# A change to a kernel

A Trainium2 kernel in raw Bass. Each change is traced through the code before it is run; then its result is given, and at the end why.

## The inputs

From the reference program:

~~~python
kernel_name = 'mk_decoder_postln_d2_seqx_r4_f333b7'
~~~

The reference program's inputs, by name, type and shape:

~~~text
x: float32 [4, 512, 512]
ctx_1024: float32 [4, 512, 256]
fside_BxSx2_0: float32 [4, 512, 2]
L0_attn_Wq: float32 [512, 512]
L0_attn_bq: float32 [512]
L0_attn_Wk: float32 [512, 512]
L0_attn_bk: float32 [512]
L0_attn_Wv: float32 [512, 512]
L0_attn_bv: float32 [512]
L0_attn_Wo: float32 [512, 512]
L0_attn_bo: float32 [512]
L0_xattn_Wq: float32 [128, 256]
L0_xattn_bq: float32 [128]
L0_xattn_Wk: float32 [128, 256]
L0_xattn_bk: float32 [128]
L0_ffn_down_w: float32 [512, 256]
L0_ffn_down_b: float32 [256]
L0_ffn_up_w: float32 [256, 512]
L0_ffn_up_b: float32 [512]
L0_ffn_router_w: float32 [512, 8]
L0_ffn_router_b: float32 [8]
L0_ffn_shared_w1: float32 [256, 256]
L0_ffn_shared_b1: float32 [256]
L0_ffn_shared_w2: float32 [256, 256]
L0_ffn_shared_b2: float32 [256]
L0_ffn_core_w: float32 [512, 512]
L0_ffn_core_b: float32 [512]
L0_ffn_e0_w1: float32 [256, 256]
L0_ffn_e0_b1: float32 [256]
L0_ffn_e0_w2: float32 [256, 256]
L0_ffn_e0_b2: float32 [256]
L0_ffn_e1_w1: float32 [256, 512]
L0_ffn_e1_b1: float32 [512]
L0_ffn_e1_w2: float32 [512, 256]
L0_ffn_e1_b2: float32 [256]
L0_ffn_e2_w1: float32 [256, 768]
L0_ffn_e2_b1: float32 [768]
L0_ffn_e2_w2: float32 [768, 256]
L0_ffn_e2_b2: float32 [256]
L0_ffn_e3_w1: float32 [256, 1024]
L0_ffn_e3_b1: float32 [1024]
L0_ffn_e3_w2: float32 [1024, 256]
L0_ffn_e3_b2: float32 [256]
L0_ffn_e4_w1: float32 [256, 256]
L0_ffn_e4_b1: float32 [256]
L0_ffn_e4_w2: float32 [256, 256]
L0_ffn_e4_b2: float32 [256]
L0_ffn_e5_w1: float32 [256, 512]
L0_ffn_e5_b1: float32 [512]
L0_ffn_e5_w2: float32 [512, 256]
L0_ffn_e5_b2: float32 [256]
L0_ffn_e6_w1: float32 [256, 768]
L0_ffn_e6_b1: float32 [768]
L0_ffn_e6_w2: float32 [768, 256]
L0_ffn_e6_b2: float32 [256]
L0_ffn_e7_w1: float32 [256, 1024]
L0_ffn_e7_b1: float32 [1024]
L0_ffn_e7_w2: float32 [1024, 256]
L0_ffn_e7_b2: float32 [256]
L1_attn_Wqkv: float32 [512, 3072]
L1_attn_Wo: float32 [2048, 512]
L1_xattn_Wq: float32 [512, 512]
L1_xattn_Wkv: float32 [256, 1024]
L1_xattn_Wout: float32 [512, 512]
L1_xattn_bout: float32 [512]
L1_ffn_w_gate: float32 [2048, 512]
L1_ffn_w_up: float32 [2048, 512]
L1_ffn_w_down: float32 [512, 2048]
~~~

## The kernel

This version passes the check below. Parts that the changes do not touch are left out, as marked.

~~~python
from contextlib import ExitStack
import concourse.bass as bass
import numpy as np
from concourse import mybir
F32 = mybir.dt.float32
F32R = mybir.dt.float32r
BF16 = mybir.dt.bfloat16
I32 = mybir.dt.int32
ACT = mybir.ActivationFunctionType
ALU = mybir.AluOpType
AX = mybir.AxisListType
P = 128
B, S, D = 4, 512, 512
NT = S // P
KD = D // P
CTX_D = 256
KC = CTX_D // P
# ... lines 18 to 23 left out
    def sb(name, shape, dtype=F32):
        return ctx.enter_context(nc.sbuf_tensor(f"{stage}_{name}", shape, dtype))
    def sem(name):
        return ctx.enter_context(nc.semaphore(f"{stage}_{name}"))
# ... lines 28 to 31 left out
    def __init__(self, sem, name, size=2):
        self.full, self.free, self.size = sem(f"{name}_full"), sem(f"{name}_free"), size
# ... lines 34 to 66 left out
        last = pe.transpose(bank[:, c * P:(c + 1) * P], rows[:, c * P:(c + 1) * P], ident)
# ... lines 68 to 70 left out
def setup(nc, m):
    with ExitStack() as ctx:
        _, sem = allocator(nc, ctx, "setup")
        made = m.setup_made = sem("made")
# ... lines 75 to 82 left out
def self_attention_0(nc, m, x, Wq, bq, Wk, bk, Wv, bv, Wo, bo, packed, a):
    HEADS, HD = 8, 64
# ... lines 85 to 94 left out
    PARTS = 2 * KD
    X0, Q0, F0 = 0, NT, NT + TILES
    SC, TA, TV, MM = F0 + NT, TILES // 2, TILES // 2, 3 * KD + 2 * GROUPS + NT
    with ExitStack() as ctx:
        sb, sem = allocator(nc, ctx, "a0")
# ... lines 100 to 102 left out
        x_rows, x_cols = sb("x_rows", [P, NT, D]), sb("x_cols", [P, KD, S])
# ... lines 104 to 137 left out
        def _(pe):
            for ring in (s.sc, s.ta, s.tv, s.mm):
                pe.sem_inc(ring.free, ring.size)
            with pe.Fori(0, B) as b:
# ... lines 142 to 162 left out
                for i in range(TILES + FEATS_LAG + 1):
# ... lines 164 to 181 left out
                    if 0 <= g < GROUPS and at in PACE:
# ... lines 183 to 188 left out
                        for k in range(GROUP):
                            h = g * GROUP + k
                            last = pe.matmul(mm[n % 2][k * HD:(k + 1) * HD, :], v_rows[:, c, h * HD:(h + 1) * HD],
                                             turned[h % TURNED][:, c, :], start=c == 0, stop=c == NT - 1,
                                             tile_position=(0, k * HD))
# ... lines 194 to 214 left out
        def _(act):
            with act.Fori(0, B) as b:
# ... lines 217 to 219 left out
                for g in range(PARTS):
# ... lines 221 to 223 left out
                    act.copy(high[:, g % 2, :], whole[:, g % 2, :]).then_inc(s.high_ready, 1)
                    for u in range(2):
                        for half in range(2 if g >= KD else 1):
                            to = k_high if g >= KD else q_parts
                            last = act.copy(to[half * HD:(half + 1) * HD, 2 * (g % KD) + u, :], whole[u * HD:(u + 1) * HD, g % 2, :])
                    last.then_inc(s.high_done, 1)
                for i in range(TILES + TA_LAG):
# ... lines 231 to 240 left out
                    if n >= 0 and n % 2 == 0:
# ... lines 242 to 245 left out
                        act.copy(turned[h % TURNED][:, :, j * P:(j + 1) * P], blocks_of(ta[0], NT)).then_inc(s.ta.free, 1)
                for j in range(NT):
                    act.wait_ge(s.sc.full, b * SC + F0 + j + 1)
                    act.copy(feats_t[:, :, j * P:(j + 1) * P], blocks_of(sc[j], KD)).then_inc(s.sc.free, 1)
        @block.vector
        def _(dve):
            with dve.Fori(0, B) as b:
                for g in range(3 * KD):
                    c = g % KD
                    if 1 <= g <= PARTS:
                        dve.wait_ge(s.high_ready, b * PARTS + g)
                        for u in range(2):
                            rows, head = slice(u * HD, (u + 1) * HD), 2 * ((g - 1) % KD) + u
# ... lines 259 to 314 left out
def cross_attention_0(nc, m, ctx_in, Wq, bq, Wk, bk, next_w, packed, a):
# ... lines 316 to 318 left out
    with ExitStack() as ctx:
        sb, sem = allocator(nc, ctx, "x0")
# ... lines 321 to 323 left out
        x_rows, x_cols = sb("x_rows", [P, NT, D]), sb("x_cols", [P, KD, S])
# ... lines 325 to 327 left out
        zeros, zeros_made = sb("zeros", [P, LATENT]), sem("zeros_made")
# ... lines 329 to 347 left out
        def _(pe):
# ... lines 349 to 354 left out
            with pe.Fori(0, B) as b:
                pe.wait_ge(s.c_loaded, b * 16 + 16)
                for j in range(NT):
                    pe.wait_ge(s.ta.free, b * TA + TA0 + j + 1)
                    turn_tile(pe, ta[(TA0 + j) % 2], c_rows[:, j, :], m.ident[:], KC).then_inc(s.ta.full, 1)
# ... lines 360 to 366 left out
                for j in range(NT):
                    n = TA0 + NT + j
                    pe.wait_ge(s.ta.free, b * TA + n + 1)
                    turn_tile(pe, ta[n % 2], x_rows[:, j, :], m.ident[:], KD).then_inc(s.ta.full, 1)
# ... lines 371 to 375 left out
                for i in range(NT):
                    pe.wait_ge(s.probs_ready, b * NT + i + 1)
                    if i % 2 == 0:
                        n = TA0 + 2 * NT + i // 2
                        pe.wait_ge(s.ta.free, b * TA + n + 1)
                        turn_tile(pe, ta[n % 2], probs[:, i, :], m.ident[:], NT).then_inc(s.ta.full, 1)
                    else:
                        pe.wait_ge(s.tv.free, b * TV + i // 2 + 1)
                        turn_tile(pe, tv[i // 2], probs[:, i, :], m.ident[:], NT).then_inc(s.tv.full, 1)
# ... lines 385 to 394 left out
        def _(act):
            act.wait_ge(s.ta.full, 1)
            act.copy(w_cols[:].rearrange("p n k d -> p (n k d)"), ta[0]).then_inc(s.ta.free, 1)
            with act.Fori(0, B) as b:
                for j in range(NT):
                    act.wait_ge(s.ta.full, b * TA + TA0 + j + 1)
                    act.copy(c_cols[:, :, j * P:(j + 1) * P], blocks_of(ta[(TA0 + j) % 2], KC)).then_inc(s.ta.free, 1)
                for j in range(NT):
                    n = TA0 + NT + j
                    act.wait_ge(s.ta.full, b * TA + n + 1)
                    act.copy(x_cols[:, :, j * P:(j + 1) * P], blocks_of(ta[n % 2], KD)).then_inc(s.ta.free, 1)
# ... lines 406 to 409 left out
                for i in range(0, NT, 2):
                    n = TA0 + 2 * NT + i // 2
                    act.wait_ge(s.ta.full, b * TA + n + 1)
                    act.copy(probs_t[:, :, i * P:(i + 1) * P], blocks_of(ta[n % 2], NT)).then_inc(s.ta.free, 1)
        @block.vector
        def _(dve):
            with dve.Fori(0, B) as b:
# ... lines 417 to 431 left out
                    dve.wait_ge(s.tv.full, b * TV + i // 2 + 1)
                    dve.tensor_copy(probs_t[:, :, i * P:(i + 1) * P], blocks_of(tv[i // 2], NT)).then_inc(s.tv.free, 1)
# ... lines 434 to 447 stand in the diff
COST_LAMBDA = 1e-07
CHUNKS = [h // P for h in HID]
CHUNK0 = [sum(CHUNKS[:e]) for e in range(EXPERTS + 1)]
CHOSEN = CHUNK0[EXPERTS]
ALL = CHOSEN + KL
# ... lines 453 to 456 left out
SPARE = (TOP_K * B * S + EXPERTS * (TOKENS - 1)) // TOKENS
TILES = SPARE + 1
def most_items():
    items, tiles = sum(PAIRS), SPARE - EXPERTS
    for length in sorted(PAIRS, reverse=True):
        more = min(tiles, B * S // TOKENS - 1)
        items, tiles = items + more * length, tiles - more
    return items
ITEMS = most_items()
FIRST = KL * LATENT
PACKED = 2 * FIRST + KL
class Packed:
    def __init__(self, nc, ctx):
        self.items = nc.dram_tensor("moe_items", (PAIR0[EXPERTS], P, PACKED), F32, kind="Internal").ap()
# ... lines 471 to 473 left out
ITEM_LOADS = 3 * sum(PAIRS) * 16
def pack_experts(pool, packed, a):
    for e in range(EXPERTS):
        for n in range(PAIRS[e]):
            to, at = packed.items[PAIR0[e] + n], slice(n * 2 * P, (n + 1) * 2 * P)
            half = KL * LATENT
            pool.dma_start(to[:, 0:half].rearrange("p (k n) -> p k n", k=KL), chunked(a[f"L0_ffn_e{e}_w1"][:, at])) \
                .then_inc(packed.items_in, 16)
            pool.dma_start(to[:, half:2 * half].rearrange("p (c n) -> p c n", c=2), chunked(a[f"L0_ffn_e{e}_w2"][at, :])) \
                .then_inc(packed.items_in, 16)
            pool.dma_start(to[:, 2 * half:PACKED], columns(a[f"L0_ffn_e{e}_b1"][at]), allow_slow_non_contiguous=True) \
                .then_inc(packed.items_in, 16)
# ... lines 486 to 492 stand in the diff
    w.up_b, w.core_b, w.router_b = sb("up_b", [P, D]), sb("core_b", [P, D]), sb("router_b", [P, EXPERTS])
    w.loaded = sem("loaded")
    w.loads = 0
    return w
def load_moe_weights(pool, w, a):
    def of(name):
        return a[f"L0_ffn_{name}"]
# ... lines 500 to 506 stand in the diff
        load(to[:], of(name).partition_broadcast(P))
    load(w.down_b[:], columns(of("down_b")), allow_slow_non_contiguous=True)
    load(w.b1[:, CHOSEN:], columns(of("shared_b1")), allow_slow_non_contiguous=True)
    for e in range(EXPERTS):
        at = slice(CHUNK0[e], CHUNK0[e] + CHUNKS[e])
        load(w.w2[:, at, :], chunked(of(f"e{e}_w2")))
        load(w.b1[:, at], columns(of(f"e{e}_b1")), allow_slow_non_contiguous=True)
        load(w.b2[e:e + 1, :], of(f"e{e}_b2").partition_broadcast(1))
def numbered(keys):
    return {key: n for n, key in enumerate(keys)}
def mixture_of_experts(nc, m, w, packed, a):
    SHARED_WEIGHT = 0.1
    COST = [float(np.float32(COST_LAMBDA) * np.float32(2 * LATENT * h)) for h in HID]
    ROUND = 1.5 * 2.0 ** 23
    T = B * NT
    HALVES = NT // 2
    ROWS = KL * TOKENS
    TURN = [SPARE] + list(range(SPARE))
    AHEAD, SLOTS, RETURNED = 4, 3, 8
# ... lines 526 to 532 stand in the diff
    mm_at = numbered([key for b in range(B) for key in [("wide", b - 1, c) for c in range(KL) if b > 0]
                      + [("down", b, g) for g in range(KL)] + [("shared", b - 1, h) for h in range(HALVES) if b > 0]]
                     + [("core", 0), ("core", 1)] + [("wide", B - 1, c) for c in range(KL)] + [("core", 2), ("core", 3)]
                     + [("shared", B - 1, h) for h in range(HALVES)] + [("core", t) for t in range(EARLY, T)]
                     + [("item", i) for i in range(ITEMS)] + [("up", t) for t in range(T)])
    with ExitStack() as ctx:
        sb, sem = allocator(nc, ctx, "moe")
        acc = sb("acc", [P, TILES, ROWS])
# ... lines 541 to 561 stand in the diff
        counts = [sb(f"counts_{i}", [P, PAD + T, EXPERTS]) for i in range(2)]
        chosen = prob
        one = sb("one", [P, 8, T])
        top, total, p1, p2, e2, g1, g2, den = (one[:, i, :] for i in range(8))
        pos, index = sb("pos", [P, 2, T]), sb("index", [P, 2, T], I32)
# ... lines 567 to 571 left out
        within, past, step = sb("within", [P, EXPERTS]), sb("past", [P, EXPERTS]), sb("step", [P, 2, EXPERTS])
        item_no, item_f = sb("item_no", [P, 1], I32), sb("item_f", [P, 1])
        which_f, which = sb("which_f", [P, 2]), sb("which", [P, 2], I32)
# ... lines 575 to 580 stand in the diff
        s.scattered, s.acc_clear, s.stored = sem("scattered"), sem("acc_clear"), sem("stored")
        s.first_in, s.second_in = [sem(f"first_in_{i}") for i in range(SLOTS)], [sem(f"second_in_{i}") for i in range(SLOTS)]
        s.rows_in = [sem(f"rows_in_{i}") for i in range(AHEAD)]
# ... lines 584 to 588 left out
        for ring, (first_bank, banks, at) in enumerate(((0, 2, hc_at), (2, 2, lg_at), (4, 4, mm_at))):
            for key, n in at.items():
                place[key], fills[key] = (first_bank + n % banks, n // banks), (s.full[ring], n + 1)
        def bank(key):
            return m.banks[place[key][0]]
        def filled(key):
            return fills[key]
        def room(key):
            i, use = place[key]
            return s.free[i], use + 1
        def emptied(key):
            i, use = place[key]
            return s.free[i], use + 2
        def full(key):
            return fills[key][0]
        def free(key):
            return s.free[place[key][0]]
# ... lines 606 to 608 left out
        def _(sp):
            sp.sem_clear(m.setup_made)
            sp.sem_clear(m.spent)
            def load_item(i):
                pair = sp.value_load(which[i:i + 1, 1:2], min_val=0, max_val=PAIR0[EXPERTS] - 1)
                source = packed.items[bass.ds(pair, 1)].rearrange("o p n -> p (o n)")
                if i >= SLOTS:
                    sp.wait_ge(*filled(("hidden", i - SLOTS)))
                sp.dma_start(item[:, i % SLOTS, 0:FIRST], source[:, 0:FIRST]).then_inc(s.first_in[i % SLOTS], 16)
                if i >= SLOTS:
                    sp.wait_ge(*filled(("item", i - SLOTS)))
                sp.dma_start(item[:, i % SLOTS, FIRST:], source[:, FIRST:]).then_inc(s.second_in[i % SLOTS], 16)
            def load_rows(n):
                if n >= AHEAD:
                    sp.wait_ge(*emptied(("turn", n - AHEAD)))
# ... lines 624 to 626 left out
            def store_tile(t):
                sp.wait_ge(*emptied(("item", min((t + 1) * max(PAIRS), ITEMS) - 1)))
# ... lines 629 to 634 left out
            sp.wait_ge(s.scattered, TOP_K * T * 16)
# ... lines 636 to 648 left out
        def _(pe):
# ... lines 650 to 652 left out
            def turn_x(b):
                for j in range(NT):
                    pe.wait_ge(*room(("x", b, j)))
                    turn_tile(pe, bank(("x", b, j)), m.x_tok[:, b * NT + j, :], m.ident[:], KD).then_inc(full(("x", b, j)), 1)
            def route_and_down(b):
# ... lines 658 to 664 stand in the diff
                    for k in range(KD):
                        last = pe.matmul(bank(("down", b, g)), w.down[:, k, g * P:(g + 1) * P], x_cols[:, k, :],
                                         start=k == 0, stop=k == KD - 1)
# ... lines 668 to 676 stand in the diff
                    pe.wait_ge(*emptied(("down", b, g)))
                for h in range(HALVES):
                    pe.wait_ge(*room(("rows", b, h)))
                    for j in range(2):
                        for g in range(KL):
                            tokens = slice((2 * h + j) * P, (2 * h + j + 1) * P)
                            last = pe.transpose(bank(("rows", b, h))[:, j * LATENT + g * P:j * LATENT + (g + 1) * P],
                                                gh_cols[:, g, tokens], m.ident[:])
                    last.then_inc(full(("rows", b, h)), 1)
            def shared_in(b):
                for c in range(KL):
                    pe.wait_ge(*room(("wide", b, c)))
# ... lines 689 to 691 left out
                    last.then_inc(full(("wide", b, c)), 1)
            def shared_out(b):
                for c in range(KL):
                    pe.wait_ge(*emptied(("wide", b, c)))
                for h in range(HALVES):
                    pe.wait_ge(*room(("shared", b, h)))
# ... lines 698 to 703 left out
            def core(t):
                b, j = divmod(t, NT)
                pe.wait_ge(*emptied(("x", b, j)))
                pe.wait_ge(*room(("core", t)))
                for k in range(KD):
                    last = pe.matmul(bank(("core", t)), gx[:, b, k, j * P:(j + 1) * P], w.core[:, k, :], start=k == 0, stop=k == KD - 1)
                last.then_inc(full(("core", t)), 1)
# ... lines 711 to 718 left out
            turn_hidden(B - 1)
            core(0)
# ... lines 721 to 727 stand in the diff
            pe.matmul(bank("rank")[:, 0:T * EXPERTS], below[:], chosen[:].rearrange("p t e -> p (t e)"),
                      start=False, stop=True, skip_group_check=True).then_inc(full("rank"), 1)
            core(2)
            core(3)
            shared_out(B - 1)
# ... lines 733 to 764 stand in the diff
                for k in range(KL):
                    for j in range(SUB):
                        last = pe.transpose(bank(("turn", n))[:, k * TOKENS + j * P:k * TOKENS + (j + 1) * P],
                                            rows_in[:, n % AHEAD, j * LATENT + k * P:j * LATENT + (k + 1) * P], m.ident[:])
                last.then_inc(full(("turn", n)), 1)
            def hidden(i):
                weight = item[:, i % SLOTS, 0:KL * LATENT].rearrange("p (k n) -> p k n", k=KL)
                pe.wait_ge(s.first_in[i % SLOTS], (i // SLOTS + 1) * 16)
                pe.wait_ge(s.x_now_ready, i + 1)
                pe.wait_ge(*room(("hidden", i)))
# ... lines 775 to 778 left out
                last.then_inc(full(("hidden", i)), 1)
            def output(i):
                weight = item[:, i % SLOTS, KL * LATENT:2 * KL * LATENT].rearrange("p (c n) -> p c n", c=2)
                pe.wait_ge(s.second_in[i % SLOTS], (i // SLOTS + 1) * 16)
                pe.wait_ge(*emptied(("hidden", i)))
                pe.wait_ge(*room(("item", i)))
# ... lines 785 to 789 left out
                last.then_inc(full(("item", i)), 1)
# ... lines 791 to 793 left out
            for i in range(ITEMS):
                if i + AHEAD < TILES:
                    turn_rows(i + AHEAD)
                if i + 1 < ITEMS:
                    hidden(i + 1)
                output(i)
            for t in range(T):
                pe.wait_ge(s.returned_used, (t + 1) * TOP_K)
                pe.wait_ge(*room(("sums", t)))
                turn_tile(pe, bank(("sums", t)), base[:, t, :], m.ident[:], KL).then_inc(full(("sums", t)), 1)
                pe.wait_ge(*emptied(("sums", t)))
                pe.wait_ge(*room(("up", t)))
                for k in range(KL):
                    last = pe.matmul(bank(("up", t)), acc_cols[:, t % 2, k * P:(k + 1) * P], w.up[:, k, :], start=k == 0, stop=k == KL - 1)
                last.then_inc(full(("up", t)), 1)
# ... lines 809 to 815 stand in the diff
            def copy_rows(b):
                for h in range(HALVES):
                    act.wait_ge(*filled(("rows", b, h)))
                    act.copy(gh_rows[:, b * NT + 2 * h:b * NT + 2 * h + 2, :].rearrange("p j d -> p (j d)"), bank(("rows", b, h))) \
                       .then_inc(free(("rows", b, h)), 1)
            def shared_in(b):
                for c in range(KL):
                    act.wait_ge(*filled(("wide", b, c)))
                    if c == 0 and b > 0:
                        act.wait_ge(*filled(("shared", b - 1, HALVES - 1)))
                    act.activation(wide[:, c, :], bank(("wide", b, c)), ACT.Gelu, bias=w.b1[:, CHOSEN + c:CHOSEN + c + 1]).then_inc(free(("wide", b, c)), 1)
            for b in range(B):
# ... lines 828 to 834 left out
                for g in range(KL):
                    act.wait_ge(*filled(("down", b, g)))
                    act.activation(gh_cols[:, g, :], bank(("down", b, g)), ACT.Gelu, bias=w.down_b[:, g:g + 1]).then_inc(free(("down", b, g)), 1)
            copy_rows(B - 1)
            act.wait_ge(s.logit_ready, 1)
            act.activation(prob[:], logit[:], ACT.Exp).then_inc(s.exp_ready, 1)
# ... lines 841 to 851 stand in the diff
                if i >= 2:
                    act.wait_ge(*filled(("hidden", i - 2)))
                act.wait_ge(*emptied(("turn", min(i + 1, TILES - 1))))
                tile = act.value_load(which[i:i + 1, 0:1], min_val=0, max_val=SPARE)
                act.copy(x_now[:, i % 2, :], turned[:, bass.ds(tile, 1), :].rearrange("p o n -> p (o n)")).then_inc(s.x_now_ready, 1)
# ... lines 857 to 859 left out
            for i in range(ITEMS):
                act.wait_ge(s.second_in[i % SLOTS], (i // SLOTS + 1) * 16)
                act.wait_ge(*filled(("hidden", i)))
                if i >= 2:
                    act.wait_ge(*filled(("item", i - 2)))
                for c in range(2):
                    last = act.activation(hid[:, i % 2, c * TOKENS:(c + 1) * TOKENS], bank(("hidden", i))[:, c * TOKENS:(c + 1) * TOKENS],
                                          ACT.Gelu, bias=item[:, i % SLOTS, PACKED - KL + c:PACKED - KL + c + 1])
                last.then_inc(free(("hidden", i)), 1)
                if i + 2 < ITEMS:
                    take_tile(i + 2)
            for t in range(T):
                act.wait_ge(*filled(("sums", t)))
                if t >= 2:
                    act.wait_ge(*filled(("up", t - 2)))
                act.copy(acc_cols[:, t % 2, 0:LATENT], bank(("sums", t))[:, 0:LATENT]).then_inc(free(("sums", t)), 1)
        @block.vector
        def _(dve):
# ... lines 878 to 884 stand in the diff
                    at = b * NT + 2 * h
                    dve.scalar_tensor_tensor(base[:, at:at + 2, :], bank(("shared", b, h)).rearrange("p (j d) -> p j d", j=2), SHARED_WEIGHT,
                                             w.shared_b2[:].unsqueeze(1).to_broadcast([P, 2, LATENT]), ALU.mult, ALU.add).then_inc(free(("shared", b, h)), 1)
            def add_core(t):
                x = m.x_tok[:, t, :]
                dve.wait_ge(*filled(("core", t)))
                dve.tensor_tensor(x, bank(("core", t)), x, ALU.add).then_inc(free(("core", t)), 1)
            for b in range(B):
                for j in range(NT):
                    dve.wait_ge(*filled(("x", b, j)))
                    if b > 0 and j == 0:
# ... lines 896 to 902 stand in the diff
                                  ALU.add).then_inc(free(("logits", b)), 1)
                if b > 0:
                    add_shared(b - 1)
            dve.drain()
            dve.tensor_tensor(logit[:], logit[:], cost[:].unsqueeze(1).to_broadcast([P, T, EXPERTS]), ALU.subtract)
# ... lines 908 to 910 left out
            dve.tensor_tensor(logit[:], logit[:], per_tile(top), ALU.subtract).then_inc(s.logit_ready, 1)
# ... lines 912 to 920 left out
            dve.wait_ge(*filled(("down", B - 1, KL - 1)))
# ... lines 922 to 938 left out
            dve.tensor_tensor(den, p2, p1, ALU.subtract).then_inc(s.gap_ready, 1)
# ... lines 940 to 942 left out
            for n, shift in enumerate((1, 2, 4, 8)):
                dve.drain()
                at, to = counts[n % 2], counts[1 - n % 2]
# ... lines 946 to 960 left out
            for n, shift in enumerate((1, 2, 4)):
                dve.drain()
                at, to = scan[n % 2], scan[1 - n % 2]
# ... lines 964 to 970 left out
            dve.tensor_tensor(place_of[:], bank("rank")[:, 0:T * EXPERTS].rearrange("p (t e) -> p t e", t=T),
                              first_row[:].unsqueeze(1).to_broadcast([P, T, EXPERTS]), ALU.add).then_inc(free("rank"), 1)
# ... lines 973 to 1022 left out
            dve.tensor_tensor(sel2[:], sel2[:], per_tile(g2), ALU.mult)
            dve.drain()
            dve.tensor_tensor(gate[:], sel1[:], sel2[:], ALU.add).then_inc(s.gate_ready, 1)
# ... lines 1026 to 1036 stand in the diff
                    dve.wait_ge(*filled(("base", b, h)))
                    dve.tensor_tensor(base[:, at:at + 2, :], bank(("base", b, h)).rearrange("p (j d) -> p j d", j=2), base[:, at:at + 2, :],
                                      ALU.add).then_inc(free(("base", b, h)), 1)
            def keep_turned(n):
                dve.wait_ge(*filled(("turn", n)))
                dve.tensor_copy(turned[:, TURN[n], :], bank(("turn", n))).then_inc(free(("turn", n)), 1)
            dve.wait_ge(s.which_ready, 1)
            for n in range(AHEAD):
                keep_turned(n)
            for i in range(ITEMS):
# ... lines 1047 to 1049 left out
                to = acc[:, bass.ds(tile, 1), :].rearrange("p o n -> p (o n)")
                dve.wait_ge(s.acc_clear, min(i + 2, TILES))
                dve.wait_ge(*filled(("item", i)))
                dve.drain()
                dve.tensor_tensor(to, bank(("item", i)), to, ALU.add).then_inc(free(("item", i)), 1)
# ... lines 1055 to 1061 left out
            def finish(t):
                b, j = divmod(t, NT)
                x = m.x_tok[:, t, :]
                dve.wait_ge(*filled(("up", t)))
                dve.tensor_tensor(x, bank(("up", t)), x, ALU.add).then_inc(free(("up", t)), 1)
# ... lines 1067 to 1071 left out
            def normalise(b):
                st = norm[b % 2]
                dve.wait_ge(s.rstd_ready, b + 1)
                for j in range(NT):
                    x = m.x_tok[:, b * NT + j, :]
                    dve.tensor_scalar(x, x, st.mean_var[:, j, 0:1], st.rstd[:, j:j + 1], ALU.subtract, ALU.mult)
            dve.wait_ge(s.x_biased, B)
            for t in range(T + 2 * LATER):
                if t < T:
                    combine(t)
                if LATER <= t < T + LATER:
                    finish(t - LATER)
                if t >= 2 * LATER and (t - 2 * LATER) % NT == NT - 1:
# ... lines 1085 to 1091 stand in the diff
                pool.memset(length[:, e:e + 1], float(PAIRS[e]))
                pool.memset(inverse[:, e:e + 1], 1.0 / PAIRS[e])
                pool.memset(middle[:, e:e + 1], (PAIRS[e] - 1) / (2.0 * PAIRS[e]))
                pool.memset(pair0[:, e:e + 1], float(PAIR0[e]))
            for i in range(2):
                pool.memset(counts[i][:, 0:PAD, :], 0.0)
                pool.memset(scan[i][:, :, 0:4], 0.0)
# ... lines 1099 to 1105 stand in the diff
                               pattern=[[1, P]], channel_multiplier=-1).then_inc(s.made, 1)
            pool.wait_ge(packed.cleared, 16)
            pool.wait_ge(s.index_ready, 1)
            pool.wait_ge(*emptied(("rows", B - 1, HALVES - 1)))
            for t in range(T):
# ... lines 1111 to 1113 left out
            pool.wait_ge(*emptied(("core", T - 1)))
            pool.wait_ge(s.scattered, TOP_K * T * 16)
            for n in range(TILES):
                pool.memset(acc[:, TURN[n], :], 0.0).then_inc(s.acc_clear, 1)
            for b in range(B):
                x = m.x_tok[:, b * NT:(b + 1) * NT, :]
                pool.tensor_tensor(x, x, w.up_b[:].unsqueeze(1).to_broadcast([P, NT, D]), ALU.add).then_inc(s.x_biased, 1)
# ... lines 1121 to 1143 left out
def self_attention_1(nc, m, tables_in, Wqkv, Wo):
# ... lines 1145 to 1183 left out
    with ExitStack() as ctx:
        sb, sem = allocator(nc, ctx, "a1")
# ... lines 1186 to 1200 left out
        s.x_loaded, s.max_ready, s.inv_ready, s.probs_ready, s.made = (sem(n) for n in ("x_loaded", "max_ready", "inv_ready", "probs_ready", "made"))
# ... lines 1202 to 1229 left out
        def _(pe):
            for ring in (s.sc, s.ta, s.mm):
                pe.sem_inc(ring.free, ring.size)
            def turn_x(b):
                pe.wait_ge(s.x_loaded, b * 16 + 16)
                for j in range(NT):
                    pe.wait_ge(s.sc.free, b * SC + j + 1)
                    turn_tile(pe, sc[j], x_rows[:, j, :], m.ident[:], KD).then_inc(s.sc.full, 1)
            def batch(b, last_one):
# ... lines 1239 to 1267 left out
                for step in plan:
                    for kind, n in step:
# ... lines 1270 to 1281 left out
                        elif kind == "turn":
                            pe.wait_ge(s.probs_ready, b * TILES + n + 1)
                            pe.wait_ge(s.ta.free, b * TA + n + 1)
                            turn_tile(pe, ta[n % 2], probs[:, n % SLOTS, :], m.ident[:], n % NT + 1).then_inc(s.ta.full, 1)
# ... lines 1286 to 1480 left out
def cross_attention_1(nc, m, ctx_in, pos_in, Wq, Wkv, Wout, bout):
    HEADS, HD, PARTS = 32, 16, 4
    ROWS = HD * PARTS
    UNITS, UH = 2 * B, HEADS // 2
# ... lines 1485 to 1494 left out
    PADS, PW = 2, PAIRS // 2
# ... lines 1496 to 1572 left out
        at = (v - 1) * STEPS
# ... lines 1574 to 1598 left out
        at = (2 * b + 2) * STEPS
# ... lines 1600 to 1616 left out
    for at, piece in enumerate(order):
# ... lines 1618 to 1633 left out
    with ExitStack() as ctx:
        sb, sem = allocator(nc, ctx, "x1")
        wq, wkv, wout = sb("wq", [P, KD, D]), sb("wkv", [P, KC, 2 * D]), sb("wout", [P, KD, D])
        bout_row = sb("bout_row", [P, D])
        x_cols, c_rows, c_cols = sb("x_cols", [P, KD, S]), sb("c_rows", [P, 2, CTX_D]), sb("c_cols", [P, KC, S])
# ... lines 1639 to 1655 left out
        s.x_biased, s.c_loaded, s.made, s.ident_ready = sem("x_biased"), sem("c_loaded"), sem("made"), sem("ident_ready")
# ... lines 1657 to 1665 left out
        def filled(piece):
            bank, n = work_at[piece]
            return s.work[bank].full, n + 1
        def emptied(piece):
            bank, n = work_at[piece]
            return s.work[bank].free, n + 2
# ... lines 1672 to 1674 left out
        def halves(piece):
            to = split[:, split_of(piece) % 2]
            return (to[:, :, 0:3:2, :], to[:, :, 1:2, :]) if piece[0] == "q" else (to[:, :, 0:2, :], to[:, :, 2:3, :])
        def rotated(piece, copies):
            rows = rot[:, split_of(piece) % 2].rearrange("p j (h d) -> p (j h) d", h=UH)
# ... lines 1680 to 1711 left out
        def _(pe):
# ... lines 1713 to 1715 left out
            def fill(piece, sub):
# ... lines 1717 to 1733 left out
                elif piece[0] == "pad":
# ... lines 1735 to 1737 left out
                    rows = split[:, split_of(source) % 2, j % 2 * UH + pad * 2 * PW:j % 2 * UH + (pad + 1) * 2 * PW, :, :]
# ... lines 1739 to 1769 left out
            for piece in order:
# ... lines 1771 to 1773 left out
                elif kind == "scores":
# ... lines 1775 to 1780 left out
                    for half in range(2):
                        slot = score_at[kind, u, n, half]
                        rows = slice(half * ROWS, (half + 1) * ROWS)
# ... lines 1784 to 1786 left out
                elif kind == "weights":
# ... lines 1788 to 1791 left out
                    for half in range(2):
                        slot = weight_at[kind, u, n, half]
                        rows = slice(half * ROWS, (half + 1) * ROWS)
# ... lines 1795 to 1797 left out
                elif kind == "shift_turn":
# ... lines 1799 to 1802 left out
                    for j in range(NT):
                        rows = shift[:, j, :, :].rearrange("p h a -> p (h a)").bitcast(F32)
# ... lines 1805 to 1827 left out
        def _(act):
            def evacuate(piece):
# ... lines 1830 to 1848 left out
                elif piece[0] == "pad":
# ... lines 1850 to 1852 left out
                    to = (q_cols if which == "q" else k_cols)[:, v % 2, pad * PW:(pad + 1) * PW, j * P:(j + 1) * P]
# ... lines 1854 to 1896 left out
        def _(dve):
# ... lines 1898 to 1922 left out
            for piece in order:
# ... lines 1924 to 1956 left out
                elif kind in ("rope_mul", "rope_swap", "rope_add"):
# ... lines 1958 to 1961 left out
                    to, swap = rot[:, p % 2], tiles(swapped[:])
# ... lines 1963 to 2027 left out
def ternary_weights(nc, m, w, w_gate, w_up, w_down):
    WEIGHTS, PARTS = 3, 4
    FREE = D * INNER // P
    PIECE = FREE // PARTS
    SLOTS = 6
    LOADS = 3
    with ExitStack() as ctx:
        sb, sem = allocator(nc, ctx, "tw")
        raw = [sb(f"raw{i}", [P, FREE]) for i in range(WEIGHTS)]
        quant = sb("quant", [P, SLOTS, PIECE], BF16)
        sums, ones, total, inv = sb("sums", [P, 3, PARTS]), sb("ones", [P, P]), sb("total", [P, 3]), sb("inv", [P, 3])
        ident_b, spare = sb("ident_b", [P, P], BF16), sb("spare", [P, PIECE], BF16)
        loaded = [sem(f"loaded{i}") for i in range(LOADS)]
        made, ident_made, summed, added, scaled, rounded = (sem(n) for n in ("made", "ident_made", "summed", "added", "scaled", "rounded"))
        full = [sem("even_full"), sem("odd_full")]
        free = [sem("even_free"), sem("odd_free")]
# ... lines 2044 to 2057 left out
        def _(sp):
            for i, source in enumerate((w_gate, w_up, w_down)):
                rows = P * PIECE // source.shape[1]
# ... lines 2061 to 2132 left out
def ternary_ffn(nc, m, w_gate, w_up, w_down, out):
    COLS = INNER // 512
    LAST = B * NT - 1
    with ExitStack() as ctx:
        sb, sem = allocator(nc, ctx, "tf")
        w = Names()
        w.gate, w.up = sb("gate", [P, KD, INNER], BF16), sb("up", [P, KD, INNER], BF16)
        w.down, w.scale = sb("down", [P, KI, D], BF16), sb("scale", [P, 3])
# ... lines 2141 to 2149 left out
        s.tq, s.ga, s.up, s.mm = (Ring(sem, n) for n in ("tq", "ga", "up", "mm"))
        s.made, s.x_ready, s.h_top, s.h_shifted, s.h_ready = (sem(n) for n in ("made", "x_ready", "h_top", "h_shifted", "h_ready"))
        s.var_ready, s.rstd_ready, s.x_done, s.stored, s.ident_made = (sem(n) for n in ("var_ready", "rstd_ready", "x_done", "stored", "ident_made"))
        tq, ga, up, mm = m.banks[0:2], m.banks[2:4], m.banks[4:6], m.banks[6:8]
# ... lines 2154 to 2171 left out
        def _(sp):
            rows = out.rearrange("b (j p) d -> p (b j) d", p=P)
# ... lines 2174 to 2315 left out
        sb, _ = allocator(nc, ctx, "all")
        m = Names()
        m.x_tok, m.ident, m.minus_half = sb("x_tok", [P, B * NT, D]), sb("ident", [P, P]), sb("minus_half", [P, NT])
        m.psum = ctx.enter_context(nc.psum_tensor("bank", [P, 8, 512], F32))
# ... lines 2320 to 2344 left out
~~~

## The check

Each version is built for the chip and then run in the instruction-level simulator with its race detector on. The run must end, and the outputs must be finite and agree with the reference within bounds. A version can fail by a data race, a semaphore race, a deadlock, NaN or inf, wrong values, a read of memory that it has not written, or a refusal by the build. The simulator fills memory that was never written with NaN and refuses most reads of bytes that still belong to an earlier tile.

## Change 1, to the kernel above

~~~diff
--- before.py
+++ after.py
@@ -434,14 +434,17 @@
                 layernorm_tail(dve, st, b, None, m, lambda j: mm[j % 2], lambda j: b * MM + 2 + j, s)
         @block.gpsimd
         def _(pool):
+            pool.memset(next_w.router[:], 0.0).then_inc(zeros_made, 1)
+            pool.memset(next_w.w2[:, ALL:, :], 0.0)
+            pool.memset(zeros[:], 0.0).then_inc(zeros_made, 1)
+            pool.wait_ge(zeros_made, 2)
             load_moe_weights(pool, next_w, a)
-            pool.memset(zeros[:], 0.0).then_inc(zeros_made, 1)
-            pool.wait_ge(zeros_made, 1)
             pool.dma_start(packed.sorted.rearrange("(t p) d -> p t d", p=P), zeros[:].unsqueeze(1).to_broadcast([P, SUB * TILES, LATENT])) \
                 .then_inc(packed.cleared, 16)
             with pool.Fori(0, B) as b:
                 layernorm_rstd(pool, st, b, m, s)
             pool.wait_ge(packed.cleared, 16)
+STRIP = 32
 HID = [256, 512, 768, 1024, 256, 512, 768, 1024]
 EXPERTS, LATENT, TOP_K = len(HID), 256, 2
 KL = LATENT // P
@@ -486,7 +489,7 @@
 def moe_weights(nc, ctx):
     sb, sem = allocator(nc, ctx, "ew")
     w = Names()
-    w.down, w.router, w.up = sb("down", [P, KD, LATENT]), sb("router", [P, KD, EXPERTS]), sb("up", [P, KL, D])
+    w.down, w.router, w.up = sb("down", [P, KD, LATENT]), sb("router", [P, KD, STRIP]), sb("up", [P, KL, D])
     w.core, w.w2, w.shared_w1 = sb("core", [P, KD, D]), sb("w2", [P, SUB * TILES, LATENT]), sb("shared_w1", [P, KL, LATENT])
     w.down_b, w.b1 = sb("down_b", [P, KL]), sb("b1", [P, ALL])
     w.b2, w.shared_b2 = sb("b2", [EXPERTS, LATENT]), sb("shared_b2", [P, LATENT])
@@ -500,7 +503,7 @@
     def load(to, source, **more):
         pool.dma_start(to, source, **more).then_inc(w.loaded, 16)
         w.loads += 16
-    for to, name in ((w.down[:], "down_w"), (w.router[:], "router_w"), (w.up[:], "up_w"), (w.core[:], "core_w"),
+    for to, name in ((w.down[:], "down_w"), (w.router[:, :, 0:EXPERTS], "router_w"), (w.up[:], "up_w"), (w.core[:], "core_w"),
                      (w.w2[:, CHOSEN:ALL, :], "shared_w2"), (w.shared_w1[:], "shared_w1")):
         load(to, chunked(of(name)))
     for to, name in ((w.shared_b2, "shared_b2"), (w.up_b, "up_b"), (w.core_b, "core_b"), (w.router_b, "router_b")):
@@ -526,7 +529,7 @@
     LATER = 2
     EARLY, PAD = 4, T // 2 + 1
     hc_at = numbered([key for b in range(B) for key in [("x", b, j) for j in range(NT)] + [("rows", b - 1, h) for h in range(HALVES) if b > 0]]
-                     + [("rows", B - 1, h) for h in range(HALVES)] + [("gates", b) for b in range(B)]
+                     + [("rows", B - 1, h) for h in range(HALVES)] + ["gates"]
                      + [("turn", n) for n in range(TILES)] + [("sums", t) for t in range(T)])
     lg_at = numbered([(kind, b) for b in range(B) for kind in ("router", "logits")] + ["rank", "const", "sum"]
                      + [("base", b, h) for b in range(B) for h in range(HALVES)] + [("hidden", i) for i in range(ITEMS)])
@@ -541,21 +544,22 @@
         gx = acc[:, 0:T, :].rearrange("p (b k) t -> p b k t", b=B)
         gh_rows = acc[:, T:T + T // 2, :].rearrange("p t (j d) -> p (t j) d", j=SUB)
         turned = w.w2[:].rearrange("p (t j) d -> p t (j d)", j=SUB)
-        logit_t = w.w2[0:EXPERTS, ALL:ALL + S // LATENT, :].rearrange("p o d -> p (o d)")
+        gb1 = w.w2[:, ALL:ALL + CHOSEN * STRIP // LATENT, :].rearrange("p o d -> p (o d)").rearrange("p (k c) -> p k c", c=STRIP)
         x_cols = sb("x_cols", [P, KD, S])
         ranked = x_cols[:].rearrange("p k t -> p (k t)").rearrange("p (n t e f) -> p n t e f", n=2, t=T, e=EXPERTS)
         over, same = ranked[:, 0], ranked[:, 1]
         rows_in = x_cols
         returned = x_cols[:].rearrange("p k (h d) -> p (k h) d", d=LATENT)
         gh_cols, wide = sb("gh_cols", [P, KL, S]), sb("wide", [P, KL, S])
-        u, rows_sum, rest = (gh_cols[0:EXPERTS, i // 2, i % 2 * LATENT:(i % 2 + 1) * LATENT] for i in range(3))
-        gate_t, x_now, hid = wide[0:EXPERTS], gh_cols, wide
+        u, rest = (gh_cols[:, 0, i * LATENT:(i + 1) * LATENT] for i in range(2))
+        gate_t, x_now, hid = wide[:, 0, :].rearrange("p (b t) -> p b t", b=B), gh_cols, wide
         acc_cols = wide
         item = sb("item", [P, SLOTS, PACKED])
+        logit_parts = item[:, 0, 0:S]
         base = sb("base", [P, T, LATENT])
         norm = [norm_buffers(lambda name, shape, i=i: sb(f"{name}_{i}", shape)) for i in range(2)]
-        gb1, ones = sb("gb1", [P, CHOSEN, EXPERTS]), sb("ones", [P, P])
-        below = sb("below", [P, P])
+        ones, below = sb("ones", [P, P]), sb("below", [P, P])
+        others_of, adder = sb("others_of", [P, P]), sb("adder", [P, STRIP])
         cost, before = sb("cost", [P, EXPERTS]), sb("before", [P, EXPERTS, EXPERTS])
         logit, prob, sel1, sel2, picked = (sb(n, [P, T, EXPERTS]) for n in ("logit", "prob", "sel1", "sel2", "picked"))
         gate, place_of = logit, picked
@@ -575,6 +579,7 @@
         s = Names()
         s.full, s.free = [sem(n) for n in ("hc_full", "lg_full", "mm_full")], [sem(f"free_{i}") for i in range(8)]
         s.x_cols_ready, s.x_biased, s.made = sem("x_cols_ready"), sem("x_biased"), sem("made")
+        s.strips_made = sem("strips_made")
         s.gb1_ready, s.rows_ready = sem("gb1_ready"), sem("rows_ready")
         s.logit_ready, s.exp_ready, s.gap_ready, s.gap_exp = (sem(n) for n in ("logit_ready", "exp_ready", "gap_ready", "gap_exp"))
         s.chosen_ready, s.index_ready, s.gate_ready, s.which_ready = (sem(n) for n in ("chosen_ready", "index_ready", "gate_ready", "which_ready"))
@@ -658,7 +663,8 @@
                 pe.wait_ge(s.x_cols_ready, b * NT + NT)
                 pe.wait_ge(*room(("router", b)))
                 for k in range(KD):
-                    last = pe.matmul(bank(("router", b))[0:EXPERTS, :], w.router[:, k, :], x_cols[:, k, :], start=k == 0, stop=k == KD - 1)
+                    last = pe.matmul(bank(("router", b))[k * STRIP:(k + 1) * STRIP, :], w.router[:, k, :], x_cols[:, k, :],
+                                     start=True, stop=True, tile_position=(0, k * STRIP))
                 last.then_inc(full(("router", b)), 1)
                 for g in range(KL):
                     pe.wait_ge(*room(("down", b, g)))
@@ -668,9 +674,10 @@
                     last.then_inc(full(("down", b, g)), 1)
                 pe.wait_ge(*emptied(("router", b)))
                 pe.wait_ge(*room(("logits", b)))
+                pe.wait_ge(s.strips_made, 2)
                 for j in range(NT):
-                    last = pe.transpose(bank(("logits", b))[:, j * EXPERTS:(j + 1) * EXPERTS], logit_t[:, j * P:(j + 1) * P],
-                                        m.ident[0:EXPERTS, 0:EXPERTS])
+                    last = pe.matmul(bank(("logits", b))[:, j * EXPERTS:(j + 1) * EXPERTS], logit_parts[:, j * P:(j + 1) * P],
+                                     adder[:, 0:EXPERTS], start=True, stop=True)
                 last.then_inc(full(("logits", b)), 1)
             def turn_hidden(b):
                 for g in range(KL):
@@ -721,7 +728,7 @@
             core(1)
             shared_in(B - 1)
             pe.wait_ge(s.chosen_ready, 1)
-            pe.wait_ge(s.made, 6)
+            pe.wait_ge(s.made, 5)
             pe.wait_ge(*room("rank"))
             pe.matmul(bank("rank")[:, 0:(T + 1) * EXPERTS], ones[:], counts[0][:, PAD - 1:, :].rearrange("p t e -> p (t e)"),
                       start=True, stop=False, skip_group_check=True)
@@ -733,32 +740,34 @@
             for t in range(EARLY, T):
                 core(t)
             pe.wait_ge(s.gate_ready, 1)
-            def turn_gates(b):
-                pe.wait_ge(*room(("gates", b)))
-                for j in range(NT):
-                    last = pe.transpose(bank(("gates", b))[0:EXPERTS, j * P:(j + 1) * P], gate[:, b * NT + j, :], m.ident[:])
-                last.then_inc(full(("gates", b)), 1)
-            turn_gates(0)
-            turn_gates(1)
+            pe.wait_ge(*room("gates"))
+            for t in range(T):
+                b, j = divmod(t, NT)
+                last = pe.matmul(bank("gates")[j * STRIP:j * STRIP + EXPERTS, b * P:(b + 1) * P], gate[:, t, :], m.ident[:],
+                                 start=True, stop=True, tile_position=(0, j * STRIP))
+            last.then_inc(full("gates"), 1)
             pe.wait_ge(s.gb1_ready, EXPERTS)
             pe.wait_ge(*room("const"))
             for k in range(CHOSEN):
-                last = pe.matmul(bank("const")[0:EXPERTS, 0:LATENT], gb1[:, k, :], w.w2[:, k, :], start=k == 0, stop=k == CHOSEN - 1)
+                g = k % (P // STRIP)
+                last = pe.matmul(bank("const")[g * STRIP:(g + 1) * STRIP, 0:LATENT], gb1[:, k, :], w.w2[:, k, :],
+                                 start=k < P // STRIP, stop=k >= CHOSEN - P // STRIP, tile_position=(0, g * STRIP))
             last.then_inc(full("const"), 1)
             pe.wait_ge(s.rows_ready, 1)
             pe.wait_ge(*room("sum"))
-            pe.matmul(bank("sum")[0:EXPERTS, 0:LATENT], ones[0:EXPERTS, 0:EXPERTS], rows_sum, start=True, stop=True).then_inc(full("sum"), 1)
+            pe.matmul(bank("sum")[:, 0:LATENT], others_of[:], u, start=True, stop=False)
+            pe.matmul(bank("sum")[:, 0:LATENT], ones[0:EXPERTS, :], w.b2[:], start=False, stop=True).then_inc(full("sum"), 1)
             pe.wait_ge(*emptied("sum"))
+            pe.wait_ge(*emptied("gates"))
             for b in range(B):
-                pe.wait_ge(*emptied(("gates", b)))
                 for h in range(HALVES):
                     pe.wait_ge(*room(("base", b, h)))
-                    for j in (2 * h, 2 * h + 1):
-                        last = pe.matmul(bank(("base", b, h))[:, j % 2 * LATENT:(j % 2 + 1) * LATENT],
-                                         gate_t[:, b % 2, j * P:(j + 1) * P], rest, start=True, stop=True)
-                    last.then_inc(full(("base", b, h)), 1)
-                if b + 2 < B:
-                    turn_gates(b + 2)
+                for j in (0, 2, 1, 3):
+                    rows = slice(j * STRIP, j * STRIP + EXPERTS)
+                    last = pe.matmul(bank(("base", b, j // 2))[:, j % 2 * LATENT:(j % 2 + 1) * LATENT], gate_t[rows, b, :], rest[rows, :],
+                                     start=True, stop=True, tile_position=(j * STRIP, 0))
+                    if j % 2 == 1:
+                        last.then_inc(full(("base", b, j // 2)), 1)
             def turn_rows(n):
                 pe.wait_ge(s.rows_in[n % AHEAD], (n // AHEAD + 1) * 16)
                 pe.wait_ge(*room(("turn", n)))
@@ -809,7 +818,6 @@
         @block.scalar
         def _(act):
             act.wait_ge(w.loaded, w.loads)
-            act.wait_ge(s.made, 1)
             for e in range(EXPERTS):
                 at = slice(CHUNK0[e], CHUNK0[e + 1])
                 act.activation(gb1[:, at, e], w.b1[:, at], ACT.Gelu).then_inc(s.gb1_ready, 1)
@@ -841,11 +849,8 @@
             shared_in(B - 1)
             act.wait_ge(s.gap_ready, 1)
             act.activation(e2, den, ACT.Exp).then_inc(s.gap_exp, 1)
-            for b in range(B):
-                act.wait_ge(*filled(("gates", b)))
-                if b >= 2:
-                    act.wait_ge(*filled(("base", b - 2, HALVES - 1)))
-                act.copy(gate_t[:, b % 2, :], bank(("gates", b))[0:EXPERTS, :]).then_inc(free(("gates", b)), 1)
+            act.wait_ge(*filled("gates"))
+            act.copy(gate_t, bank("gates").rearrange("p (b t) -> p b t", b=B)).then_inc(free("gates"), 1)
             def take_tile(i):
                 if i == 0:
                     act.wait_ge(*filled(("base", B - 1, HALVES - 1)))
@@ -878,7 +883,15 @@
             dve.wait_ge(w.loaded, w.loads)
             dve.tensor_tensor(w.up_b[:], w.up_b[:], w.core_b[:], ALU.add)
             dve.tensor_scalar(w.shared_b2[:], w.shared_b2[:], SHARED_WEIGHT, None, ALU.mult)
-            dve.wait_ge(s.made, 6)
+            for g in range(P // STRIP):
+                strip = slice(g * STRIP, (g + 1) * STRIP)
+                unit = m.ident[strip, strip]
+                strips = unit.unsqueeze(1).to_broadcast([STRIP, P // STRIP, STRIP])
+                dve.tensor_copy(adder[strip, :], unit)
+                last = dve.tensor_scalar(others_of[strip, :].rearrange("p (r c) -> p r c", c=STRIP), strips, -1.0, 1.0, ALU.mult, ALU.add)
+            last.then_inc(s.strips_made, 1)
+            dve.drain().then_inc(s.strips_made, 1)
+            dve.wait_ge(s.made, 5)
             def add_shared(b):
                 for h in range(HALVES):
                     dve.wait_ge(*filled(("shared", b, h)))
@@ -896,7 +909,7 @@
                         dve.wait_ge(*filled(("down", b - 1, KL - 1)))
                     dve.tensor_copy(x_cols[:, :, j * P:(j + 1) * P], blocks_of(bank(("x", b, j)), KD)).then_inc(s.x_cols_ready, 1)
                 dve.wait_ge(*filled(("router", b)))
-                dve.tensor_copy(logit_t, bank(("router", b))[0:EXPERTS, :]).then_inc(free(("router", b)), 1)
+                dve.tensor_copy(logit_parts, bank(("router", b))).then_inc(free(("router", b)), 1)
                 dve.wait_ge(*filled(("logits", b)))
                 bias = w.router_b[:].unsqueeze(1).to_broadcast([P, NT, EXPERTS])
                 dve.tensor_tensor(logit[:, b * NT:(b + 1) * NT, :], bank(("logits", b))[:, 0:NT * EXPERTS].rearrange("p (j e) -> p j e", j=NT), bias,
@@ -1026,11 +1039,10 @@
             for t in range(EARLY, T):
                 add_core(t)
             dve.wait_ge(*filled("const"))
-            dve.tensor_copy(u, bank("const")[0:EXPERTS, 0:LATENT])
-            dve.tensor_tensor(rows_sum, bank("const")[0:EXPERTS, 0:LATENT], w.b2[:], ALU.add).then_inc(s.rows_ready, 1)
+            dve.tensor_copy(u, bank("const")[:, 0:LATENT]).then_inc(s.rows_ready, 1)
             dve.drain().then_inc(free("const"), 1)
             dve.wait_ge(*filled("sum"))
-            dve.tensor_tensor(rest, bank("sum")[0:EXPERTS, 0:LATENT], u, ALU.subtract).then_inc(free("sum"), 1)
+            dve.tensor_copy(rest, bank("sum")[:, 0:LATENT]).then_inc(free("sum"), 1)
             for b in range(B):
                 for h in range(HALVES):
                     at = b * NT + 2 * h
@@ -1085,7 +1097,6 @@
                     normalise((t - 2 * LATER) // NT)
         @block.gpsimd
         def _(pool):
-            pool.memset(gb1[:], 0.0).then_inc(s.made, 1)
             pool.memset(ones[:], 1.0).then_inc(s.made, 1)
             for e in range(EXPERTS):
                 pool.memset(cost[:, e:e + 1], COST[e])
@@ -1099,7 +1110,7 @@
             pool.iota(item_no[:], pattern=[[0, 1]], base=0, channel_multiplier=1)
             pool.memset(before[:], 1.0).then_inc(s.made, 1)
             pool.memset(below[:], 1.0).then_inc(s.made, 1)
-            pool.wait_ge(s.made, 4)
+            pool.wait_ge(s.made, 3)
             pool.affine_select(out=before[:], in_=before[:], compare_op=ALU.is_gt, fill=0.0, base=0,
                                pattern=[[1, EXPERTS], [-1, EXPERTS]], channel_multiplier=0).then_inc(s.made, 1)
             pool.affine_select(out=below[:], in_=below[:], compare_op=ALU.is_gt, fill=0.0, base=0,
~~~

### Trace

1. The hunks in order:
- x0 pool: memsets of `next_w.router`, `next_w.w2[:, ALL:, :]` and `zeros`; `zeros_made` wait 1 becomes 2; `STRIP = 32`.
- `w.router` widens from 8 to 32 columns; its load fills columns 0:8.
- `hc_at`: four gates keys become one.
- Views: `gb1` into w2, `logit_parts` into item slot 0, `u`/`rest` in gh_cols, `gate_t` in wide; new `others_of`, `adder`, `strips_made`.
- PE: router in four column strips, logits by `adder`, gates in one bank, const in four strips, sum by two matmuls, base in four row tiles.
- ACT: `made` wait removed, one gates copy. DVE: strip constants, wider copies. Pool: gb1 memset removed, `made` 6→5 and 4→3.

2. Zeroing in x0. The router memset and zeros memset each increment `zeros_made`; `pool.wait_ge(zeros_made, 2)` needs both, so the router DMA follows its memset. The w2 memset has no increment, but the loads write `w.w2[:, CHOSEN:ALL, :]` and expert chunks below CHOSEN, never rows from ALL. The zeros DMA waits as well. Nothing is exposed here.

3. Does `gb1` fit? CHOSEN = 5120/128 = 40 and ALL = 42. `ROWS = KL * TOKENS` is copied as one 512-column bank, so TOKENS = 256 and SUB = 2. SPARE = (4096 + 2040)//256 = 23, TILES = 24, so w2 has 48 rows. gb1 takes 40*32/256 = 5 rows, 42 to 46. ACT writes columns 0..7 of each k; columns 8..31 keep the x0 zeros. `keep_turned` overwrites this space on DVE only after `filled("const")`. It fits and its lifetime holds.

4. The `made` counts. Printed increments are ones, before, below (3), then two affine selects (5). The waits of 3 and 5 agree. ACT's removed wait guarded only the removed memset. Waits in left-out lines cannot be judged.

5. Router and logits. For k = 0..3 the output is partitions 32k..32k+31, with lhsT [128, 32] and rhs [128, 512]. The Trainium skill's PSUM page makes the zero region bank × quadrant, so four starts do not clear one another, and different column tiles may share a bank. All 128 rows are written before `dve.tensor_copy(logit_parts, ...)`. Then `adder[32g+c, e]` is 1 only at c = e, so the logits matmul sums the four partial products. `emptied(("router", b))` orders PE behind the copy. For the next b, DVE has passed `filled(("logits", b))` before rewriting logit_parts. Item slot 0 is later loaded from a `which` value, itself derived from the routing; the precise SP wait is left out.

6. `strips_made`: one increment comes from the last tensor_scalar and one from the drain; PE waits for 2, hence for all eight instructions. Each has one SBUF input, and input and output start in the same quadrant. `others_of[k, m]` is 1 unless k%32 = m%32.

7. Const and sum. k = 0..3 start the four strips, k = 36..39 stop them; each strip accumulates ten products in its own quadrant. Group interleaving across partitions also occurs in `self_attention_0`. Rows 8..31 of each strip are zero. The sum is Σ over e'≠e of u plus all b2, equal to the old `sum - u`. The two sum matmuls share row group 0, so the second is not on a disjoint row tile. `rows_ready` follows the copy of u, and `emptied("sum")` follows the copy of rest. Values agree.

8. Gates. x and rows use 16 + 8 = 24 keys, so gates is n = 24, bank 0, use 12; turn 0 is n = 25, bank 1. Every n is filled in PE order. Each matmul writes 8 rows at 32j, columns b*128.. . ACT copies all 128 rows. Are rows 8..31 of each strip unwritten? Bank 0 received full 128-row x and rows transposes earlier, so they are stale but written, and base reads only `slice(j * STRIP, j * STRIP + EXPERTS)`. `wide` is free, because PE completes shared_out before gates. hid and x_now writes come after `filled(("base", B - 1, HALVES - 1))`, which is the last base matmul, j = 3. This closes.

9. Base. lg numbering: eight router/logits, rank 8, const 9, sum 10, so base(0,0) is n = 11, bank 3, and base(0,1) is n = 12, bank 2. The loop `for j in (0, 2, 1, 3)` issues:
- j=0: row tile 0, bank 3, columns 0:256
- j=2: row tile 64, bank 2, columns 0:256
- j=1: row tile 32, bank 3, columns 256:512
- j=3: row tile 96, bank 2, columns 256:512

Both room waits precede all four; no wait stands between j=0 and j=1. The question is whether PE queue order separates them. The Trainium skill's TensorE page says matmuls on distinct row groups run concurrently, starts about 4 ns apart, while completion is in program order. Each streams 256 columns, over 100 ns even at one column per 2.4 GHz cycle, so j=1 begins while j=0 is still writing bank 3. One intervening issue in j=2 does not cover that.

10. The PSUM page says different row tiles may not access one bank at once and that software must synchronise them; two such TensorE writes of one tiling mode to one bank × quadrant raise the collision error at four or more fp32 columns. Here both write all four quadrants, on disjoint columns, which does not exempt them. The same pairs recur for b = 1 (banks 3 and 2 again) and on to b = 3. In the old code K was 8 rows at partition 0 for every j, one row tile, hence no overlap. Completion signalling is sound: j=1's increment implies j=0 done. The exposure is the simultaneous bank access alone.

11. Legality and space. Base operands start at 0/32/64/96 and match their tile positions; gates outputs likewise. The SBUF change is +384 (router) − 1280 (gb1) + 512 + 128 bytes, a net saving. No build fault is visible.

12. Weighing: arithmetic, semaphore counts, lifetimes and written bytes all close. The one fault found is the base loop's unsynchronised row tiles in shared banks, first at b = 0 between j=0 and j=1. It breaks a stated PSUM rule; whether the detector treats two instructions of one PE queue as ordered is not settled by the printed lines. The forecast is a PSUM bank conflict there, with substantial room for a pass if queue order is accepted.

Verdict before the run: it fails with a data race (chance of passing: 50 in 100).

### Result

The version failed with a data race.

~~~text
PsumBankConflict: PSUM bank conflict (core 0): PE WRITE(bank) and the earlier PE WRITE(bank) both use PSUM bank 3, partitions 0-31, and nothing orders them: the earlier instruction is PE instruction #1937 and engine PE is only synchronized with PE instructions through #1936. PSUM collision: two Tensor Engine matmuls from different row tiles (stationary operands at SBUF partitions 0 and 32, tiling mode 32x128) write the same PSUM bank quadrant (partitions 0-127 and 0-127) without ordering. The PE array runs different row tiles of one tiling mode concurrently; on trn2 this is NRT error 1004 (PSUM_COLLISION) at 4 or more fp32 columns per matmul and silently wrong sums at 1-2 columns.
Prior Instruction I-4369 :  PE Matmult wait:S[moe_free_2]>=7 out=[dt.float32@bank_set+1536:[[4096, 128], [1, 256]]] in=[dt.float32@moe_gh_cols_set+256:[[1024, 8], [1, 256]], dt.float32@moe_wide_set:[[1024, 8], [1, 128]]] start_tensor_calc=True stop_tensor_calc=True tile_size=(32, 128) tile_position=(0, 0) 
Current Instruction I-4371 :  PE Matmult out=[dt.float32@bank_set+1792:[[4096, 128], [1, 256]]] in=[dt.float32@moe_gh_cols_set+33024:[[1024, 8], [1, 256]], dt.float32@moe_wide_set+32768:[[1024, 8], [1, 128]]] start_tensor_calc=True stop_tensor_calc=True tile_size=(32, 128) tile_position=(32, 0)  update:S[moe_lg_full]++1
~~~

## Trying a fix

Steps 9 and 10 found it: I-4369 is j=0 at b = 0, columns 0:256 of bank 3 (offset 1536), and I-4371 is j=1, columns 256:512 (offset 1792). Each bank should therefore hold one row tile's products, so two batches share it instead of two j.

~~~diff
--- before.py
+++ after.py
@@ -533,5 +533,5 @@
                      + [("turn", n) for n in range(TILES)] + [("sums", t) for t in range(T)])
     lg_at = numbered([(kind, b) for b in range(B) for kind in ("router", "logits")] + ["rank", "const", "sum"]
-                     + [("base", b, h) for b in range(B) for h in range(HALVES)] + [("hidden", i) for i in range(ITEMS)])
+                     + [("base", j, h) for h in range(HALVES) for j in range(NT)] + [("hidden", i) for i in range(ITEMS)])
     mm_at = numbered([key for b in range(B) for key in [("wide", b - 1, c) for c in range(KL) if b > 0]
                       + [("down", b, g) for g in range(KL)] + [("shared", b - 1, h) for h in range(HALVES) if b > 0]]
@@ -760,13 +760,15 @@
             pe.wait_ge(*emptied("sum"))
             pe.wait_ge(*emptied("gates"))
-            for b in range(B):
-                for h in range(HALVES):
-                    pe.wait_ge(*room(("base", b, h)))
-                for j in (0, 2, 1, 3):
-                    rows = slice(j * STRIP, j * STRIP + EXPERTS)
-                    last = pe.matmul(bank(("base", b, j // 2))[:, j % 2 * LATENT:(j % 2 + 1) * LATENT], gate_t[rows, b, :], rest[rows, :],
-                                     start=True, stop=True, tile_position=(j * STRIP, 0))
-                    if j % 2 == 1:
-                        last.then_inc(full(("base", b, j // 2)), 1)
+            for h in range(HALVES):
+                for first in range(0, NT, 2):
+                    for j in (first, first + 1):
+                        pe.wait_ge(*room(("base", j, h)))
+                    for b in (2 * h, 2 * h + 1):
+                        for j in (first, first + 1):
+                            rows = slice(j * STRIP, j * STRIP + EXPERTS)
+                            last = pe.matmul(bank(("base", j, h))[:, b % 2 * LATENT:(b % 2 + 1) * LATENT], gate_t[rows, b, :], rest[rows, :],
+                                             start=True, stop=True, tile_position=(j * STRIP, 0))
+                            if b % 2 == 1:
+                                last.then_inc(full(("base", j, h)), 1)
             def turn_rows(n):
                 pe.wait_ge(s.rows_in[n % AHEAD], (n // AHEAD + 1) * 16)
@@ -1044,10 +1046,10 @@
             dve.wait_ge(*filled("sum"))
             dve.tensor_copy(rest, bank("sum")[:, 0:LATENT]).then_inc(free("sum"), 1)
-            for b in range(B):
-                for h in range(HALVES):
-                    at = b * NT + 2 * h
-                    dve.wait_ge(*filled(("base", b, h)))
-                    dve.tensor_tensor(base[:, at:at + 2, :], bank(("base", b, h)).rearrange("p (j d) -> p j d", j=2), base[:, at:at + 2, :],
-                                      ALU.add).then_inc(free(("base", b, h)), 1)
+            for h in range(HALVES):
+                for j in range(NT):
+                    two = base[:].rearrange("p (b j) d -> p b j d", j=NT)[:, 2 * h:2 * h + 2, j, :]
+                    dve.wait_ge(*filled(("base", j, h)))
+                    dve.tensor_tensor(two, bank(("base", j, h)).rearrange("p (b d) -> p b d", b=2), two,
+                                      ALU.add).then_inc(free(("base", j, h)), 1)
             def keep_turned(n):
                 dve.wait_ge(*filled(("turn", n)))
~~~

Both writes of a bank now come from one row tile, and its next row tile waits through room for DVE's read. There are still eight base keys, n = 11 to 18, and ("base", B - 1, HALVES - 1) stays last, so ACT's wait holds. DVE adds tiles 4b + j through a strided view. The risks are that view and a second fault in later code that the stop hid. Chance of passing: 85 in 100.

The patched version passed the check.

The run confirms the cure, although the patched version was not run on a chip. A bank is written by one row tile until DVE has read it, and j = 0 and j = 1 may still overlap in banks 3 and 2. The patch gives up an overlap: j = 2 and j = 3 now wait for DVE to empty those banks, where the change issued all four row tiles of a batch between waits.

## Why change 1 failed

The deciding rule is on the PSUM page of the Trainium skill: different row tiles may not write one bank at the same time, and software must order them. Neither disjoint columns nor PE queue order does so for row tiles of one tiling mode.

The kernel before the change also put two j in one bank, but all operands sat on partitions 0 to 7, one row tile. A chip would be harmed too: the page measured error 1004 at four or more fp32 columns, and here there are 256. This kernel on a chip is not run.

The trace in hindsight. The forecast was right, and steps 9 and 10 decided it.

Step 3 is false in "ACT writes columns 0..7 of each k": `gb1[:, at, e]` writes, for each k, only the one column e whose chunk range holds k. The other 31 columns are the zeros memset in x0, which the const product also needs. The finding does not depend on it.

Step 12's doubt, whether PE queue order counts as ordering, is settled: for different row tiles of one tiling mode that write the same PSUM bank quadrant it does not. Steps 4 and 5 declared left-out lines. No second fault was named, and the patched version passed without showing one.

To carry over. When a change moves matmul operands to different start partitions to use separate row tiles of one tiling mode, check that no two of those tiles write the same PSUM bank quadrant without a wait or an explicit drain between them. Disjoint columns and PE issue order do not separate them.
